# A change to a kernel

A Trainium2 kernel in Tile. Each change is traced through the code before it is run; then its result is given, and at the end why.

## The inputs

From the reference program:

~~~python
kernel_name = 'mk_conv_attn_hybrid_d2_conv_nchw256_99c4c0'
~~~

The reference program's inputs, by name, type and shape:

~~~text
x: float32 [2, 256, 48, 48]
L0_conv_Wq: float32 [256, 256]
L0_conv_bq: float32 [256]
L0_conv_Wk: float32 [256, 256]
L0_conv_bk: float32 [256]
L0_conv_Wv: float32 [256, 256]
L0_conv_bv: float32 [256]
L0_conv_Wp: float32 [64, 2]
L0_conv_bp: float32 [64]
L0_conv_Wfc: float32 [2304, 256]
L0_conv_w1: float32 [256, 1, 3, 3]
L0_conv_w2: float32 [256, 1, 3, 3]
L0_conv_rate1: float32 []
L0_conv_rate2: float32 []
L1_attn_W_in: float32 [1160, 256]
L1_attn_conv_w: float32 [640, 4]
L1_attn_conv_b: float32 [640]
L1_attn_dt_bias: float32 [8]
L1_attn_A_log: float32 [8]
L1_attn_Dp: float32 [8]
L1_attn_gnorm_w: float32 [512]
L1_attn_norm_w: float32 [256]
L1_attn_W_out: float32 [256, 512]
L1_ffn_Wg: float32 [256, 8]
L1_ffn_bg: float32 [8]
L1_ffn_W1: float32 [8, 256, 1024]
L1_ffn_b1: float32 [8, 1024]
L1_ffn_W2: float32 [8, 1024, 256]
L1_ffn_b2: float32 [8, 256]
~~~

## The kernel

This version passes the check below. Parts that the changes do not touch are left out, as marked.

~~~python
from contextlib import ExitStack
import numpy as np
import concourse.bass as bass
import concourse.tile as tile
from concourse import mybir
from concourse._compat import with_exitstack
F32 = mybir.dt.float32
I32 = mybir.dt.int32
AF = mybir.ActivationFunctionType
ALU = mybir.AluOpType
AX = mybir.AxisListType
P = 128
B, C, H, W = 2, 256, 48, 48
N = H * W
NH = C // P
HD = 64
PAD = 3
HP = H + 2 * PAD
QR, QC = 8, 16
KR, KC = QR + 2 * PAD, QC + 2 * PAD
# ... lines 21 to 27 stand in the diff
NM = CONV // P
ZH = DI // 2
ZG = ZH + SH
XBC = 2 * ZG
DPROJ = XBC + CONV
NJ = 3
TB = NJ * P
NBLK = N // TB
GRP = 6
E, HID = 8, 1024
NHC = HID // P
TR = 256
CAP = B * N
PART = CAP + TR
NT = 2 * B * N // TR + E - 1
NROWS = E * PART + (E - 1) * TR
XW = C + E + 1
WCOL = NH * HID + NHC * C + NHC + C + E
F32_EPS = float(np.finfo(np.float32).eps)
# ... lines 47 to 53 stand in the diff
    _n += _k
NVEC = _n
# ... lines 56 to 62 stand in the diff
NROW = _n
_CST = {}
_n = 0
for _name, _k in (
    ("ident", P), ("le", P), ("gt", P), ("group", P), ("amask", NKEY), ("rank", E),
    ("base", E), ("thr", CAP // TR), ("tri", E * E), ("tid", NT), ("part", 1),
):
    _CST[_name] = (_n, _n + _k)
    _n += _k
NCST = _n
def bcast(ap, axis, shape):
    return ap.unsqueeze(axis).to_broadcast(shape)
def together(*streams):
    streams = list(streams)
    while streams:
        for s in list(streams):
            if next(s, StopIteration) is StopIteration:
                streams.remove(s)
        yield
def interleave(*streams):
    for _ in together(*streams):
        pass
class Kernel:
    def __init__(self, ctx, tc, ins, out):
        self.ctx, self.tc, self.nc = ctx, tc, tc.nc
        self.ins, self.out = ins, out
    def pool(self, name, bufs, ctx=None, **kw):
        return (ctx or self.ctx).enter_context(self.tc.tile_pool(name=name, bufs=bufs, **kw))
    def bank(self):
        return self.ps.tile([P, 512], F32, tag="bank", name="bank")
    def banks(self):
        return self.ps2.tile([P, 2, 512], F32, tag="banks", name="banks")
    def setup(self):
        nc, ins = self.nc, self.ins
        self.ps = self.pool("ps", 4, space=bass.MemoryType.PSUM)
        self.ps2 = self.pool("ps2", 2, space=bass.MemoryType.PSUM)
        self.const = const = self.pool("const", 1)
        self.small = self.pool("small", 4)
        cst = const.tile([P, NCST], F32, name="cst")
        nc.sync.dma_start(cst, ins["cst"])
        vec = const.tile([P, NVEC], F32, name="vec")
        nc.sync.dma_start(vec, ins["vec"])
        row = const.tile([P, NROW], F32, name="row")
        nc.sync.dma_start(row, ins["row"].to_broadcast([P, NROW]))
        self.c = {k: cst[:, a:b] for k, (a, b) in _CST.items()}
# ... lines 108 to 111 left out
        nc.vector.memset(self.half, -0.5)
        self.ones = const.tile([P, P], F32, name="ones")
        nc.vector.memset(self.ones, 1.0)
    def rsqrt(self, out, in_, eps, scale=1.0):
        nc = self.nc
        k = in_.shape[-1]
        t = self.small.tile([P, k], F32, tag=f"rs{k}", name="rs")
        nc.vector.tensor_scalar(t, in_, scale, eps, ALU.mult, ALU.add)
        nc.gpsimd.tensor_tensor(out, t, self.half[:, :k], ALU.pow)
    def layer0(self, ctx):
# ... lines 122 to 152 stand in the diff
        st = self.small.tile([P, 6, 6], F32, tag="gst", name="gst")
        for i in range(6):
            nc.vector.bn_stats(st[:, i, :], x[:, i * 384 : (i + 1) * 384])
        mv = self.small.tile([P, 2], F32, tag="gmv", name="gmv")
        nc.vector.bn_aggr(mv, st)
        ps = self.bank()
        nc.tensor.matmul(ps[:, 0:1], lhsT=self.c["group"], rhs=mv[:, 0:1], start=True, stop=True)
        mean = self.small.tile([P, 1], F32, tag="gmean", name="gmean")
        nc.vector.tensor_copy(mean, ps[:, 0:1])
        d = self.small.tile([P, 1], F32, tag="gd", name="gd")
        nc.vector.tensor_sub(d, mv[:, 0:1], mean)
        vd = self.small.tile([P, 1], F32, tag="gvd", name="gvd")
        nc.vector.scalar_tensor_tensor(vd, d, d, mv[:, 1:2], ALU.mult, ALU.add)
        ps = self.bank()
# ... lines 167 to 173 stand in the diff
        )
        mid = slice(PAD, PAD + H)
        for j in range(PAD):
            nc.gpsimd.tensor_copy(xp[:, mid, j : j + 1], xp[:, mid, 2 * PAD - j : 2 * PAD - j + 1])
            lo, hi = PAD + W + j, PAD + W - 2 - j
            nc.gpsimd.tensor_copy(xp[:, mid, lo : lo + 1], xp[:, mid, hi : hi + 1])
# ... lines 180 to 308 stand in the diff
                for i, (kr, nr) in enumerate(KCH):
                    nk = nr * KC
                    nc.tensor.matmul(
                        po[j * HD : (j + 1) * HD, :P], lhsT=val[:nk, i, a * HD : (a + 1) * HD], rhs=pt[:nk, j, i, :],
# ... lines 313 to 319 stand in the diff
        win = wts.tile([P, NH, DPROJ], F32, name="win")
        nc.sync.dma_start(win, ins["W_in"].rearrange("(h p) o -> p h o", p=P))
        wout = wts.tile([P, DI // P, C + E], F32, name="wout")
        nc.sync.dma_start(wout[:, :, :C], ins["W_out"].rearrange("(h p) o -> p h o", p=P))
        na = wts.tile([P, SH], F32, name="na")
        nc.scalar.activation(na, r["A_log"], AF.Exp)
        nc.vector.tensor_scalar(na, na, -1.0, None, ALU.mult)
        sw = wts.tile([P, E], F32, name="sw")
        self.l1 = dict(win=win, wout=wout, na=na, sw=sw)
    def scale_weights(self):
        nc, l1, v = self.nc, self.l1, self.v
        wg = [l1["win"][:, k, ZG + ZH : XBC] for k in range(NH)]
        ps = self.bank()
        for k in range(NH):
            nc.tensor.matmul(ps[:, :E], lhsT=self.ones, rhs=wg[k], start=k == 0, stop=k == NH - 1)
        nc.vector.tensor_copy(l1["sw"], ps[:, :E])
# ... lines 336 to 342 stand in the diff
            ps = self.bank()
            for k in range(NH):
                nc.tensor.transpose(ps[:, k * P : (k + 1) * P], w[:, k * P : (k + 1) * P], self.ident)
            nc.scalar.copy(turned, self.halves(ps[:, :C]))
            ps = self.bank()
            for k in range(NH):
                nc.tensor.matmul(ps[:, :E], lhsT=turned[:, k, :], rhs=wg[k], start=k == 0, stop=k == NH - 1)
            nc.vector.tensor_copy(l1["wout"][:, m, C:], ps[:, :E])
    def transposes(self, out, pieces, engine=None):
        nc = self.nc
        ps = self.bank()
        n = 0
        for piece in pieces:
            k = piece.shape[0]
            nc.tensor.transpose(ps[: piece.shape[-1], n : n + k], piece, self.ident[:k, :k])
            n += k
        (engine or nc.scalar.copy)(out, ps[:, :n])
    def halves(self, ap):
        return ap.rearrange("p (k q) -> p k q", k=NH)
    def residual(self, c):
        b, j = divmod(c, NBLK * NJ)
# ... lines 364 to 367 left out
    def mamba(self, ctx):
        self.m = self.pool("m", 2, ctx)
        self.blocks, self.chunks = {}, {}
        nblk, nchunk = B * NBLK, B * NBLK * NJ
# ... lines 372 to 376 left out
        gate = iter(())
        for step in range(-NJ * 2, nchunk + 4):
            for p in reversed(range(len(front))):
                k, r = divmod(step + len(front) - 1 - p, NJ)
                if r == 0 and 0 <= k < nblk:
                    front[p](k)
                    next(gate, None)
            for stage, lag in stages:
                c = step - lag
                if 0 <= c < nchunk:
                    if stage == self.out_stage and c in starts:
                        self.group = dict(first=c, n=groups[starts.index(c)])
                    stage(c)
                next(gate, None)
            done = step - 3
            if done in starts[1:] or done == nchunk:
                for _ in gate:
                    pass
                gate = self.gate(self.group)
        for _ in gate:
            pass
    def norms(self, k):
        nc, small = self.nc, self.small
        b, blk = divmod(k, NBLK)
        t = self.m.tile([P, NJ, C], F32, tag="t", name="t", bufs=2)
        st = small.tile([P, NJ, 6], F32, tag="lst", name="lst")
        mv = small.tile([P, NJ, 2], F32, tag="lmv", name="lmv")
        for j in range(NJ):
            cols = slice(blk * TB + j * P, blk * TB + (j + 1) * P)
            self.transposes(t[:, j, :], [self.x[b][:, h, cols] for h in range(NH)])
# ... lines 407 to 416 left out
        nc.vector.tensor_scalar(rs1, rs, 1.0, None, ALU.add)
# ... lines 418 to 431 left out
        nc.vector.tensor_tensor(msw, bcast(mean, 2, [P, NJ, E]), bcast(self.l1["sw"], 1, [P, NJ, E]), ALU.mult)
        self.blocks[k] = dict(t=t, kap=kap, msw=msw)
    def project_0(self, k):
        nc, block = self.nc, self.blocks[k]
        t = block.pop("t")
# ... lines 437 to 439 left out
        else:
            nc.vector.tensor_copy(xn[:, :, 0:3], self.blocks[k - 1]["xn"][:, :, TB:])
# ... lines 442 to 444 left out
        block["bc"] = self.m.tile([P, TB], F32, tag="bc", name="bc", bufs=3)
        for m in range(2):
            self.convolve(block, m)
    def project_1(self, k):
        nc, block = self.nc, self.blocks[k]
# ... lines 450 to 454 left out
        ct = block["ct"] = self.m.tile([DS, TB], F32, tag="ct", name="ct", bufs=3)
        nc.sync.dma_start(ct, bc[DS:P, :])
    def convolve(self, block, m):
        nc = self.nc
        xn, win = block["xn"], self.l1["win"]
        ps = self.bank()
        self.project(ps[:, : TB + 3], lambda k: win[:, k, XBC + m * P : XBC + (m + 1) * P], lambda k: xn[:, k, :])
        wc = self.v["conv_w"][:, 4 * m : 4 * m + 4]
        out = block["xc"][:, m, :] if m < NM - 1 else block["bc"]
        nc.scalar.activation(
            out, ps[:, 3 : TB + 3], AF.Identity, bias=self.v["conv_b"][:, m : m + 1], scale=wc[:, 3:4]
        )
        for i in range(3):
            nc.vector.scalar_tensor_tensor(out, ps[:, i : i + TB], wc[:, i : i + 1], out, ALU.mult, ALU.add)
    def gates(self, block, j):
        nc = self.nc
        xn, win = block["xn"], self.l1["win"]
        cols = slice(3 + j * P, 3 + (j + 1) * P)
        ps = self.banks()
        for h in range(2):
            self.project(
                ps[:, h, :ZG], lambda k: xn[:, k, cols], lambda k: win[:, k, h * ZG : (h + 1) * ZG]
            )
        z = block["z", j] = self.m.tile([P, DI], F32, tag="z", name="z", bufs=7)
        nc.scalar.activation(z.rearrange("p (h q) -> p h q", h=2), ps[:, :, :ZH], AF.Silu)
        if j == 0:
            block["dt"] = self.small.tile([P, NJ, SH], F32, tag="dt", name="dt")
            block["gp"] = self.small.tile([P, NJ, E], F32, tag="gp", name="gp")
        nc.vector.tensor_tensor(block["dt"][:, j, :], ps[:, 0, ZH:ZG], self.r["dt_bias"], ALU.add)
        nc.vector.scalar_tensor_tensor(
            block["gp"][:, j, :], ps[:, 1, ZH:ZG], block["kap"][:, j : j + 1], block["msw"][:, j, :],
            ALU.mult, ALU.add,
        )
    def gates_0(self, k):
        for j in range(2):
            self.gates(self.blocks[k], j)
    def gates_1(self, k):
        nc, block = self.nc, self.blocks[k]
# ... lines 493 to 495 left out
        a = block["a"] = self.small.tile([P, NJ, SH], F32, tag="a", name="a")
        nc.vector.tensor_tensor(a, dt, bcast(self.l1["na"], 1, [P, NJ, SH]), ALU.mult)
    def sums(self, k):
        nc, small, block = self.nc, self.small, self.blocks[k]
        n = NJ * SH
        a = block["a"].rearrange("p j s -> p (j s)")
        ps = self.bank()
# ... lines 503 to 505 left out
        ex = block["ex"] = small.tile([P, 2, NJ, SH], F32, tag="ex", name="ex")
        nc.scalar.activation(ex.rearrange("p i j s -> p (i j s)"), ps[:, : 2 * n], AF.Exp)
        et = block["et"] = small.tile([DS, NJ, SH], F32, tag="et", name="et")
        nc.scalar.activation(et.rearrange("p j s -> p (j s)"), ps[:DS, 2 * n : 3 * n], AF.Exp)
    def softplus(self, x):
        nc, small = self.nc, self.small
        e, w, c = (small.tile([P, NJ, SH], F32, tag=f"sp{k}", name=f"sp{k}") for k in range(3))
        nc.vector.tensor_scalar(e, x, -1.0, None, ALU.mult)
        nc.vector.tensor_tensor(e, e, x, ALU.min)
        nc.scalar.activation(e, e, AF.Exp)
# ... lines 516 to 525 left out
    def token_stage(self, c):
        nc, hp = self.nc, self.hp
        block, j = self.blocks[c // NJ], c % NJ
        cols = slice(j * P, (j + 1) * P)
# ... lines 530 to 549 left out
        nc.gpsimd.tensor_tensor(hp(y), hp(xt), bcast(self.r["Dp"], 2, wide), ALU.mult)
    def decay_stage(self, c):
        nc, ch = self.nc, self.chunks[c]
        block, cols, al = ch["block"], ch["cols"], ch.pop("al")
# ... lines 554 to 568 left out
        block, j, y = ch["block"], ch["j"], ch["y"]
# ... lines 570 to 584 left out
    def y_stage(self, c):
        nc, ch = self.nc, self.chunks[c]
        mt, xd, y = ch.pop("mt"), ch.pop("xd"), ch["y"]
        py = self.bank()
        for s in range(SH):
            cols = slice(s * HD, (s + 1) * HD)
            nc.tensor.matmul(py[:, cols], lhsT=mt[:, s, :], rhs=xd[:, cols], start=True, stop=True)
        nc.vector.tensor_add(y, py, y)
        nc.gpsimd.tensor_mul(y, y, ch["block"]["z", ch["j"]])
        sq = self.m.tile([P, DI], F32, tag="sq", name="sq", bufs=1)
        ss = self.small.tile([P, 1], F32, tag="ss", name="ss")
        nc.scalar.activation(sq, y, AF.Square, accum_out=ss)
# ... lines 597 to 607 left out
        block, yt, rg = ch["block"], ch["yt"], ch["rg"]
# ... lines 609 to 612 left out
        ps = self.bank()
# ... lines 614 to 626 left out
    def gate(self, group):
        nc, small = self.nc, self.small
        n, first = group["n"], group["first"]
        shape = [P, n, E]
# ... lines 631 to 641 left out
        nc.vector.tensor_tensor(lg, lg, bcast(self.r["bg"], 1, shape), ALU.add)
# ... lines 643 to 654 left out
        def first_max(name, x):
            top, oh, pick = new(f"top{name}"), new(f"oh{name}", E), new(f"pick{name}")
# ... lines 657 to 672 left out
        ps = self.bank()
        flat = cnt.rearrange("p j e -> p (j e)")
        nc.tensor.matmul(ps[:, 0 : n * E], lhsT=self.c["le"], rhs=flat, start=True, stop=True)
        nc.tensor.matmul(ps[:, n * E : 2 * n * E], lhsT=self.ones, rhs=flat, start=True, stop=True)
        nc.vector.tensor_scalar(sm, e, 1.0, None, ALU.add)
        nc.vector.reciprocal(sm, sm)
        nc.vector.tensor_tensor(w, oh2, bcast(e, 2, shape), ALU.mult)
        nc.vector.tensor_add(w, oh1, w)
        nc.vector.tensor_tensor(u2[:, :n, C : C + E], w, bcast(sm, 2, shape), ALU.mult)
        yield
        place = new("place", E)
        for i in range(n):
            nc.vector.tensor_add(place[:, i, :], ps[:, i * E : (i + 1) * E], self.taken)
            nc.vector.tensor_add(self.taken, ps[:, (n + i) * E : (n + i + 1) * E], self.taken)
            if i == 2:
                yield
        rowf, rows = new("rowf", 2), new("rows", 2, dtype=I32)
        for k, oh in enumerate((oh1, oh2)):
            nc.vector.tensor_tensor(oh, oh, place, ALU.mult)
            nc.vector.tensor_reduce(rowf[:, :, k], oh, AX.X, ALU.add)
        nc.vector.tensor_copy(rows, rowf)
        for i in range(n):
            for k in range(2):
                put = nc.gpsimd.indirect_dma_start(
                    self.xs, bass.IndirectOffsetOnAxis(ap=rows[:, i, k : k + 1], axis=0), u2[:, i, :], None
                )
                self.tc.declare_no_dep(put.ins, group="rows", reason="every row of the table is written once")
                self.tc.add_to_no_dep_group("rows", put.ins)
            yield
    def plan(self):
        nc, small = self.nc, self.small
        n, k, tri, tid = P, CAP // TR, self.c["tri"], self.c["tid"]
        rows = small.tile([n, E], F32, tag="prows", name="prows", bufs=1)
        nc.vector.tensor_sub(rows, self.taken, self.c["base"])
        full = small.tile([n, E, k], F32, tag="pfull", name="pfull", bufs=1)
        nc.vector.tensor_tensor(full, bcast(rows, 2, [n, E, k]), bcast(self.c["thr"], 1, [n, E, k]), ALU.is_gt)
        tiles = small.tile([n, E], F32, tag="ptiles", name="ptiles", bufs=1)
        nc.vector.tensor_reduce(tiles, full, AX.X, ALU.add)
        nc.vector.tensor_scalar(tiles, tiles, 1.0, None, ALU.max)
        sums = small.tile([n, E, E], F32, tag="psums", name="psums", bufs=1)
        nc.vector.tensor_tensor(sums, bcast(tiles, 1, [n, E, E]), tri.rearrange("p (a b) -> p a b", a=E), ALU.mult)
        end = small.tile([n, E], F32, tag="pend", name="pend", bufs=1)
        nc.vector.tensor_reduce(end, sums, AX.X, ALU.add)
        shape = [n, NT, E]
        done = small.tile(shape, F32, tag="pdone", name="pdone", bufs=1)
        nc.vector.tensor_tensor(done, bcast(tid, 2, shape), bcast(end, 1, shape), ALU.is_ge)
        which = small.tile([n, NT], F32, tag="pwhich", name="pwhich", bufs=1)
        nc.vector.tensor_reduce(which, done, AX.X, ALU.add)
        nc.vector.tensor_tensor(done, done, bcast(end, 1, shape), ALU.mult)
        begin = small.tile([n, NT], F32, tag="pbegin", name="pbegin", bufs=1)
# ... lines 723 to 725 left out
        nc.vector.scalar_tensor_tensor(begin, which, float(PART), begin, ALU.mult, ALU.add)
        nc.vector.tensor_scalar(which, which, float(E - 1), float(P), ALU.min, ALU.mult)
        where = small.tile([n, 2, NT], I32, tag="pwhere", name="pwhere", bufs=1)
        ends = small.tile([n, E], I32, tag="pends", name="pends", bufs=1)
        nc.vector.tensor_scalar(ends, self.taken, 1.0, None, ALU.add)
        nc.vector.tensor_copy(where[:, 0, :], begin)
        nc.vector.tensor_copy(where[:, 1, :], which)
        return where, ends
    def value(self, ap, engines, most):
        loads, v = self.nc.values_load_multi_w_load_instructions(
            ap, engines, min_val=0, max_val=most, bass_reorder=False,
            skip_runtime_bounds_check_because="plan() computes it from counts that sum to 2 B N",
# ... lines 738 to 741 left out
    def expert_rows(self, rows):
        return rows.rearrange("(j p) c -> p j c", p=P)
    def experts(self, ctx):
        nc, ins = self.nc, self.ins
        hp = self.pool("eh", 2, ctx)
        ew = self.pool("ew", 2, ctx)
        where, ends = self.plan()
        sp = [mybir.EngineType.SP]
        shape = [P, TR // P, E]
        fetched, turned, hidden = {}, {}, {}
        def fill(e):
            row = self.value(ends[0:1, e : e + 1], sp, NROWS - TR)
            put = self.tc.keep_in_program_order(
                nc.sync.dma_start(
                    self.expert_rows(self.xs[bass.ds(row, TR), :]), bcast(self.none, 1, [P, TR // P, XW])
                )
            )
            self.tc.declare_no_dep(put.ins, group="fill", reason="every part of the table has its own")
            self.tc.add_to_no_dep_group("fill", put.ins)
        def fetch(i):
            x = hp.tile([P, TR // P, XW], F32, tag="ex", name="ex", bufs=3)
# ... lines 763 to 766 left out
            row = self.value(where[0:1, 0, i : i + 1], sp, NROWS - TR)
            part = self.value(where[0:1, 1, i : i + 1], sp, (E - 1) * P)
            nc.sync.dma_start(x, self.expert_rows(self.xs[bass.ds(row, TR), :]))
            wt = ew.tile([P, WCOL], F32, tag="wt", name="wt")
            self.tc.keep_in_program_order(nc.sync.dma_start(wt, ins["We"][bass.ds(part, P), :]))
            fetched[i] = x, wt
        def turn(i):
            x, wt = fetched[i]
            xt = hp.tile([P, NH, TR], F32, tag="ext", name="ext")
            self.transposes(
                xt.rearrange("p k q -> p (k q)"),
                [x[:, j, k * P : (k + 1) * P] for k in range(NH) for j in range(TR // P)], nc.vector.tensor_copy,
            )
            own = hp.tile(shape, F32, tag="own", name="own")
            nc.vector.tensor_tensor(own, x[:, :, C : C + E], bcast(wt[:, WCOL - E :], 1, shape), ALU.mult)
            weight = hp.tile([P, TR // P], F32, tag="weight", name="weight")
            nc.vector.tensor_reduce(weight, own, AX.X, ALU.add)
            turned[i] = xt, weight
        def up(i):
            xt, wt = turned[i][0], fetched[i][1]
            w1 = wt[:, : NH * HID].rearrange("p (k o) -> p k o", k=NH)
            b1 = wt[:, WCOL - C - NHC - E : WCOL - C - E]
            hid = hidden[i] = hp.tile([P, NHC, TR], F32, tag="hid", name="hid")
            for c in range(NHC):
                ps = self.bank()
                for k in range(NH):
                    nc.tensor.matmul(
                        ps[:, :TR], lhsT=w1[:, k, c * P : (c + 1) * P], rhs=xt[:, k, :],
                        start=k == 0, stop=k == NH - 1,
                    )
                nc.scalar.activation(hid[:, c, :], ps[:, :TR], AF.Gelu, bias=b1[:, c : c + 1])
        def down(i):
            (x, wt), weight, hid = fetched.pop(i), turned.pop(i)[1], hidden.pop(i)
            w2 = wt[:, NH * HID : NH * HID + NHC * C].rearrange("p (k o) -> p k o", k=NHC)
            b2 = wt[:, WCOL - C - E : WCOL - E]
            y = hp.tile([P, TR // P, C], F32, tag="ey", name="ey")
            for j in range(TR // P):
                po = self.ps2.tile([P, 2, 512], F32, tag="banks", name="po")[:, 0, :C]
                for c in range(NHC):
                    nc.tensor.matmul(
                        po, lhsT=hid[:, c, j * P : (j + 1) * P], rhs=w2[:, c, :], start=c == 0, stop=c == NHC - 1
                    )
                nc.vector.tensor_add(y[:, j, :], po, b2)
                nc.vector.tensor_scalar(y[:, j, :], y[:, j, :], weight[:, j : j + 1], None, ALU.mult)
                token = x[:, j, XW - 1 :].bitcast(I32)
                nc.gpsimd.indirect_dma_start(
                    self.acc, bass.IndirectOffsetOnAxis(ap=token, axis=0), y[:, j, :], None, compute_op=ALU.add
# ... lines 814 to 816 left out
        turn(0)
# ... lines 818 to 820 left out
        for i in range(NT):
            up(i)
            if i + 1 < NT:
                turn(i + 1)
# ... lines 825 to 827 left out
        blocks = []
        for g in range(B * NBLK):
            t = hp.tile([P, NJ, C], F32, tag="t", name="t", bufs=B * NBLK)
            nc.sync.dma_start(t, self.acc[g * TB : (g + 1) * TB, :].rearrange("(j p) c -> p j c", p=P))
            blocks.append(t)
        for g, t in enumerate(blocks):
            b, blk = divmod(g, NBLK)
            for k in range(NH):
                o = hp.tile([P, TB], F32, tag="o", name="o", bufs=6)
                self.transposes(
                    o, [t[:, j, k * P : (k + 1) * P] for j in range(NJ)], (nc.scalar.copy, nc.vector.tensor_copy)[k]
                )
                nc.sync.dma_start(self.out[b, k * P : (k + 1) * P, blk * TB : (blk + 1) * TB], o)
    def run(self):
        nc = self.nc
        self.setup()
        xpool = self.pool("x", 1)
        self.x = [xpool.tile([P, NH, N], F32, name=f"x{b}") for b in range(B)]
        for b in range(B):
            for h in range(NH):
# ... lines 848 to 853 stand in the diff
        nc.sync.dma_start(self.acc[B * N :, :], self.none[:, :C])
        nc.vector.tensor_scalar(self.none[:, XW - 1 :].bitcast(I32), self.c["part"], float(B * N), None, ALU.add)
        for i in range(E - 1):
            rows = self.xs[E * PART + i * TR : E * PART + (i + 1) * TR, :]
            nc.sync.dma_start(self.expert_rows(rows), bcast(self.none, 1, [P, TR // P, XW]))
        with ExitStack() as l0:
            self.layer0(l0)
        up = self.pool("route", 1)
        self.taken = up.tile([P, E], F32, name="taken")
        nc.vector.tensor_copy(self.taken, self.c["base"])
        self.first_weights = self.pool("ew0", 1).tile([P, WCOL], F32, name="wt")
        nc.sync.dma_start(self.first_weights, self.ins["We"][0:P, :])
# ... lines 866 to 868 left out
            self.experts(ffn)
@with_exitstack
def tile_kernel(ctx, tc, ins, out):
    Kernel(ctx, tc, ins, out).run()
def _constants():
    i = np.arange(P)
    le = (i[:, None] <= i[None, :]).astype(np.float32)
    group = np.where(i[:, None] // 8 == i[None, :] // 8, np.float32(1 / 8), np.float32(0)).astype(np.float32)
    q, key = np.arange(QR * QC), np.arange(NKEY)
# ... lines 878 to 884 stand in the diff
             "base": np.tile(np.arange(E, dtype=np.float32) * PART - 1, (P, 1)),
             "thr": np.tile(np.arange(CAP // TR, dtype=np.float32) * TR, (P, 1)),
             "tri": np.tile(np.tril(np.ones((E, E), np.float32)).reshape(1, -1), (P, 1)),
             "part": np.arange(P, dtype=np.float32)[:, None],
# ... lines 889 to 897 stand in the diff
    at = lambda k: i["L1_attn_" + k]
    ff = lambda k: i["L1_ffn_" + k]
# ... lines 900 to 906 stand in the diff
    rows = lambda a: a.reshape(E, -1, P, a.shape[-1]).transpose(0, 2, 1, 3).reshape(E, P, -1)
    experts = np.concatenate(
        [rows(ff("W1")), rows(ff("W2")), ff("b1").reshape(E, NHC, P).transpose(0, 2, 1),
# ... lines 910 to 916 stand in the diff
    z, xbc, dt = w[:, :DI], w[:, DI : DI + CONV], w[:, DI + CONV :]
    w_in = np.concatenate([z[:, :ZH], dt, z[:, ZH:], ff("Wg"), xbc], axis=1)
# ... lines 919 to 925 stand in the diff
        "row": np.concatenate([row[k] for k in _ROW])[None, :],
        **_constants(),
    }
    return {k: np.ascontiguousarray(a) for k, a in out.items()}
def kernel(**inputs):
    import concourse.bacc as bacc
    from concourse.bass_utils import run_bass_kernel_spmd
    arrays = _arrays(inputs)
    nc = bacc.Bacc("TRN2", target_bir_lowering=False, num_devices=1)
    ins = {
        k: nc.dram_tensor(f"in_{k}", a.shape, mybir.dt.from_np(a.dtype), kind="ExternalInput").ap()
        for k, a in arrays.items()
    }
    out = nc.dram_tensor("out", (B, C, N), F32, kind="ExternalOutput").ap()
    with tile.TileContext(nc) as tc:
        tile_kernel(tc, ins, out)
    r = run_bass_kernel_spmd(nc, [{f"in_{k}": a for k, a in arrays.items()}], core_ids=[0])
    return r.results[0]["out"].reshape(B, C, H, W)
~~~

## The check

Each version is built for the chip and then run in the instruction-level simulator with its race detector on. The run must end, and the outputs must be finite and agree with the reference within bounds. A version can fail by a data race, a semaphore race, a deadlock, NaN or inf, wrong values, a read of memory that it has not written, or a refusal by the build. The simulator fills memory that was never written with NaN and refuses most reads of bytes that still belong to an earlier tile. Tile gives a tile its slot at its first write; tiles of one tag take their slots in the order in which the code first writes them, while other ready work may be reordered; a deadlock over slots is found when the kernel is built.

## Change 1, to the kernel above

~~~diff
--- before.py
+++ after.py
@@ -21,7 +21,10 @@
 NKEY = KR * KC
 KCH = ((0, 5), (5, 5), (10, 4))
 NRB, NCB = H // QR, W // QC
-NATT = 3
+NBQ = NRB * NCB
+KG = 9
+VR = 18
+CR = 24
 NEG = -3.0e38
 DI, DS, SH = 512, 64, 8
 CONV = DI + 2 * DS
@@ -47,7 +50,7 @@
 _VEC = {}
 _n = 0
 for _name, _k in (
-    ("bq", NH), ("bk", NH), ("bp", 1), ("w1", NH * 9), ("w2", NH * 9), ("norm_w", NH),
+    ("bq", NH), ("bk", NH), ("bv", NH), ("bp", 1), ("w1", NH * 9), ("w2", NH * 9), ("norm_w", NH),
     ("gnorm_w", DI // P), ("conv_w", NM * 4), ("conv_b", NM),
 ):
     _VEC[_name] = (_n, _n + _k)
@@ -56,7 +59,7 @@
 _ROW = {}
 _n = 0
 for _name, _k in (
-    ("bv", C), ("dt_bias", SH), ("A_log", SH), ("Dp", SH), ("bg", E), ("rate1", 1), ("rate2", 1),
+    ("dt_bias", SH), ("A_log", SH), ("Dp", SH), ("bg", E), ("rate1", 1), ("rate2", 1),
 ):
     _ROW[_name] = (_n, _n + _k)
     _n += _k
@@ -122,31 +125,77 @@
         nc, ins, v, r = self.nc, self.ins, self.v, self.r
         wts = self.pool("l0w", 1, ctx)
         self.xpp = self.pool("xpp", 1, ctx)
-        self.att = self.pool("att", NATT, ctx)
+        self.att = self.pool("att", 3, ctx)
         w = {}
         for k in ("Wq", "Wk", "Wv"):
             w[k] = wts.tile([P, NH, C], F32, name=k)
             nc.scalar.dma_start(w[k], ins[k].rearrange("(h p) o -> p h o", p=P))
-        wp = wts.tile([2, P], F32, name="wp")
+        wp = wts.tile([1, 2, P], F32, name="wp")
         nc.scalar.dma_start(wp, ins["Wp"])
-        pos = self.xpp.tile([2, HP, HP], F32, tag="kp0", name="pos")
-        nc.scalar.dma_start(pos, ins["pos"].rearrange("a (r c) -> a r c", r=HP))
+        pos = wts.tile([1, 2, HP], F32, name="pos")
+        nc.scalar.dma_start(pos, ins["pos"])
         bq8 = wts.tile([P, NH], F32, name="bq8")
-        nc.vector.tensor_scalar(bq8, v["bq"], HD ** -0.5, None, ALU.mult)
+        nc.vector.tensor_scalar(bq8, v["bq"], -(HD ** -0.5), None, ALU.mult)
         bkp = wts.tile([P, NH], F32, name="bkp")
         nc.vector.tensor_scalar(bkp, v["bk"], v["bp"], None, ALU.add)
         w2r = wts.tile([P, NH * 9], F32, name="w2r")
         nc.vector.tensor_scalar(w2r, v["w2"], r["rate2"], None, ALU.mult)
-        pe = wts.tile([P, HP, HP], F32, name="pe")
-        for g in range(6):
-            ps = self.bank()
-            nc.tensor.matmul(ps[:, : 9 * HP], lhsT=wp, rhs=pos[:, 9 * g : 9 * g + 9, :], start=True, stop=True)
-            nc.scalar.copy(pe[:, 9 * g : 9 * g + 9, :], ps[:, : 9 * HP].rearrange("p (r c) -> p r c", r=9))
-        self.l0 = dict(w, bq8=bq8, bkp=bkp, w2r=w2r, pe=pe)
+        bv1 = wts.tile([P, NH], F32, name="bv1")
+        nc.vector.tensor_scalar(bv1, v["bv"], r["rate1"], None, ALU.mult)
+        nc.gpsimd.tensor_scalar(w["Wv"], w["Wv"], r["rate1"], None, ALU.mult)
+        pcol = wts.tile([P, HP], F32, name="pcol")
+        ps = self.bank()
+        nc.tensor.matmul(ps[:, :HP], lhsT=wp[:, 0, :], rhs=pos[:, 0, :], start=True, stop=True)
+        nc.vector.tensor_copy(pcol, ps[:, :HP])
+        self.l0 = dict(w, bq8=bq8, bkp=bkp, w2r=w2r, bv1=bv1, pcol=pcol, wp=wp, pos=pos)
+        self.kp = [self.xpp.tile([P, HP, HP], F32, name=f"kp{h}") for h in range(NH)]
+        self.xp, self.q, self.att_blocks = {}, {}, {}
+        self.copied = [0] * B
+        nblk = B * NBQ
+        late = {}
         for b in range(B):
-            self.layer0_image(b)
+            at = b * NBQ
             if b == 0:
-                self.scale_weights()
+                self.group_norm(b, 0)
+                self.group_norm(b, 1)
+                for g in range(2):
+                    self.keys(b, g)
+                self.queries(b, 0)
+                pairs = [[0, 1, 2, 3]] + [[2 * n + 4, 2 * n + 5] for n in range(4)]
+                for n, some in enumerate(pairs):
+                    late.setdefault(n, []).extend((self.values, b, p) for p in some)
+            else:
+                for h in range(NH):
+                    late.setdefault(at - 15 + h, []).append((self.group_norm, b, h))
+                for p in range(12):
+                    late.setdefault(at - 12 + p, []).append((self.values, b, p))
+                for g in range(2):
+                    late.setdefault(at - 8 + 3 * g, []).append((self.keys, b, g))
+                late.setdefault(at - 2, []).append((self.queries, b, 0))
+            for rb in range(1, NRB):
+                late.setdefault(at + NCB * rb - 2, []).append((self.queries, b, rb))
+                if rb < NRB - 1:
+                    late.setdefault(max(0, at + NCB * rb - 4), []).append((self.keys, b, rb + 1))
+        late.setdefault(8, []).append((self.scale_weights,))
+        convs = {}
+        for step in range(nblk + 3):
+            b, i = divmod(step, NBQ)
+            if b < B and i == 0:
+                conv = convs[b] = self.conv_steps(b)
+            ops = iter(range(4 if step < nblk else 0))
+            def tap():
+                if next(ops, None) is not None:
+                    next(conv, None)
+            for stage, lag in ((self.mix, 3), (self.turn, 2), (self.weigh, 1), (self.score, 0)):
+                if 0 <= step - lag < nblk:
+                    stage(step - lag, tap)
+            for what, *args in late.pop(step, ()):
+                what(*args)
+            for _ in range(4):
+                tap()
+            if i == NBQ - 1:
+                for _ in conv:
+                    pass
     def group_norm(self, b, h):
         nc = self.nc
         x = self.x[b][:, h, :]
@@ -167,7 +216,7 @@
         nc.tensor.matmul(ps[:, 0:1], lhsT=self.c["group"], rhs=vd, start=True, stop=True)
         rstd = self.small.tile([P, 1], F32, tag="grstd", name="grstd")
         self.rsqrt(rstd, ps[:, 0:1], 1e-5)
-        xp = self.xpp.tile([P, HP, HP], F32, tag=f"xp{h}", name=f"xp{h}")
+        xp = self.xpp.tile([P, HP, HP], F32, tag=f"xp{h}", name=f"xp{h}", bufs=2)
         nc.vector.tensor_scalar(
             xp[:, PAD : PAD + H, PAD : PAD + W], x.rearrange("p (r c) -> p r c", r=H),
             mean, rstd, ALU.subtract, ALU.mult,
@@ -180,129 +229,154 @@
         for j in range(PAD):
             nc.gpsimd.tensor_copy(xp[:, j, :], xp[:, 2 * PAD - j, :])
             nc.gpsimd.tensor_copy(xp[:, PAD + H + j, :], xp[:, PAD + H - 2 - j, :])
-        return xp
-    def conv_steps(self, b, xp):
+        self.xp[b, h] = xp
+    def conv_steps(self, b):
         nc = self.nc
         def taps(o, i, w, off, first):
-            for k in sorted(range(9), key=lambda k: k != 4):
-                di, dj = k // 3 - 1, k % 3 - 1
-                r0, r1 = max(0, -di), min(H, H - di)
-                c0, c1 = max(0, -dj), min(W, W - dj)
-                src = i[:, off + r0 + di : off + r1 + di, off + c0 + dj : off + c1 + dj]
-                dst = o[:, r0:r1, c0:c1]
-                if first and k == 4:
-                    nc.vector.tensor_scalar(dst, src, w[:, k : k + 1], None, ALU.mult)
-                else:
-                    nc.vector.scalar_tensor_tensor(dst, src, w[:, k : k + 1], dst, ALU.mult, ALU.add)
-                if k not in (0, 4):
+            for top in range(0, H, CR):
+                for k in sorted(range(9), key=lambda k: k != 4):
+                    di, dj = k // 3 - 1, k % 3 - 1
+                    r0, r1 = max(top, -di), min(top + CR, H - di)
+                    c0, c1 = max(0, -dj), min(W, W - dj)
+                    src = i[:, off + r0 + di : off + r1 + di, off + c0 + dj : off + c1 + dj]
+                    dst = o[:, r0:r1, c0:c1]
+                    if first and k == 4:
+                        nc.vector.tensor_scalar(dst, src, w[:, k : k + 1], None, ALU.mult)
+                    else:
+                        nc.vector.scalar_tensor_tensor(dst, src, w[:, k : k + 1], dst, ALU.mult, ALU.add)
                     yield
+                if first:
+                    nc.scalar.activation(o[:, top : top + CR, :], o[:, top : top + CR, :], AF.Relu)
         for h in range(NH):
             cols = slice(9 * h, 9 * h + 9)
             hid = self.att.tile([P, H, W], F32, tag="hid", name="hid", bufs=1)
-            yield from taps(hid, xp[h], self.v["w1"][:, cols], PAD, True)
-            nc.scalar.activation(hid, hid, AF.Relu)
+            yield from taps(hid, self.xp[b, h], self.v["w1"][:, cols], PAD, True)
             x = self.x[b][:, h, :].rearrange("p (r c) -> p r c", r=H)
             yield from taps(x, hid, self.l0["w2r"][:, cols], 0, False)
-    def layer0_image(self, b):
+    def queries(self, b, rb):
         nc, l0 = self.nc, self.l0
-        xp = [self.group_norm(b, h) for h in range(NH)]
-        q, kp = [], []
+        q = self.q[b, rb] = self.att.tile([P, NH, NCB, QR * QC], F32, tag="q", name="q", bufs=2)
+        rows = slice(PAD + rb * QR, PAD + (rb + 1) * QR)
         for h in range(NH):
-            qh = self.xpp.tile([P, NRB, NCB, QR * QC], F32, tag=f"q{h}", name=f"q{h}")
-            for rb in range(NRB):
-                ps = self.bank()
-                rows = slice(PAD + rb * QR, PAD + (rb + 1) * QR)
-                for k in range(NH):
-                    nc.tensor.matmul(
-                        ps[:, : QR * W], lhsT=l0["Wq"][:, k, h * P : (h + 1) * P],
-                        rhs=xp[k][:, rows, PAD : PAD + W], start=k == 0, stop=k == NH - 1,
-                    )
-                for cb in range(NCB):
-                    nc.scalar.activation(
-                        qh[:, rb, cb, :].rearrange("p (r c) -> p r c", r=QR),
-                        ps[:, : QR * W].rearrange("p (r c) -> p r c", r=QR)[:, :, cb * QC : (cb + 1) * QC],
-                        AF.Identity, bias=l0["bq8"][:, h : h + 1], scale=HD ** -0.5,
-                    )
-            q.append(qh)
-            kh = self.xpp.tile([P, HP, HP], F32, tag=f"kp{h}", name=f"kp{h}")
-            for g in range(6):
-                ps = self.bank()
-                for k in range(NH):
-                    nc.tensor.matmul(
-                        ps[:, : 9 * HP], lhsT=l0["Wk"][:, k, h * P : (h + 1) * P],
-                        rhs=xp[k][:, 9 * g : 9 * g + 9, :], start=k == 0, stop=k == NH - 1,
-                    )
-                nc.vector.scalar_tensor_tensor(
-                    kh[:, 9 * g : 9 * g + 9, :].rearrange("p r c -> p (r c)"), ps[:, : 9 * HP],
-                    l0["bkp"][:, h : h + 1],
-                    l0["pe"][:, 9 * g : 9 * g + 9, :].rearrange("p r c -> p (r c)"), ALU.add, ALU.add,
-                )
-            kp.append(kh)
-        def blocks(first):
-            for i in range(first, NRB * NCB, NATT):
-                yield from self.attend(b, i // NCB, i % NCB, xp, q, kp)
-        interleave(*[blocks(i) for i in range(NATT)], self.conv_steps(b, xp))
-    def attend(self, b, rb, cb, xp, q, kp):
-        nc, l0, att = self.nc, self.l0, self.att
-        r0, c0 = rb * QR, cb * QC
-        win = att.tile([P, NH, NKEY], F32, tag="win", name="win")
-        for k in range(NH):
-            nc.gpsimd.tensor_copy(
-                win[:, k, :].rearrange("p (r c) -> p r c", r=KR), xp[k][:, r0 : r0 + KR, c0 : c0 + KC]
-            )
-        val = att.tile([P, len(KCH), C], F32, tag="val", name="val")
-        for i, (kr, nr) in enumerate(KCH):
             ps = self.bank()
-            nk = nr * KC
             for k in range(NH):
                 nc.tensor.matmul(
-                    ps[:nk, :C], lhsT=win[:, k, kr * KC : (kr + nr) * KC], rhs=l0["Wv"][:, k, :],
+                    ps[:, : QR * W], lhsT=l0["Wq"][:, k, h * P : (h + 1) * P],
+                    rhs=self.xp[b, k][:, rows, PAD : PAD + W], start=k == 0, stop=k == NH - 1,
+                )
+            for cb in range(NCB):
+                nc.scalar.activation(
+                    q[:, h, cb, :].rearrange("p (r c) -> p r c", r=QR),
+                    ps[:, : QR * W].rearrange("p (r c) -> p r c", r=QR)[:, :, cb * QC : (cb + 1) * QC],
+                    AF.Identity, bias=l0["bq8"][:, h : h + 1], scale=-(HD ** -0.5),
+                )
+    def keys(self, b, g):
+        nc, l0 = self.nc, self.l0
+        rows = slice(KG * g, KG * (g + 1))
+        shape = [P, KG, HP]
+        for h in range(NH):
+            ps = self.bank()
+            for k in range(NH):
+                nc.tensor.matmul(
+                    ps[:, : KG * HP], lhsT=l0["Wk"][:, k, h * P : (h + 1) * P], rhs=self.xp[b, k][:, rows, :],
+                    start=k == 0, stop=False,
+                )
+            nc.tensor.matmul(
+                ps[:, : KG * HP], lhsT=l0["wp"][:, 1, :], rhs=bcast(l0["pos"][:, 1, rows], 2, [1, KG, HP]),
+                start=False, stop=True,
+            )
+            nc.vector.scalar_tensor_tensor(
+                self.kp[h][:, rows, :], ps[:, : KG * HP].rearrange("p (r c) -> p r c", r=KG),
+                l0["bkp"][:, h : h + 1], bcast(l0["pcol"], 1, shape), ALU.add, ALU.add,
+            )
+    def values(self, b, pair):
+        nc, npos, p0 = self.nc, HP * HP, 2 * P * pair
+        flat = [self.xp[b, h].rearrange("p r c -> p (r c)") for h in range(NH)]
+        raster = self.vraster[b]
+        parts = [(p, min(P, npos - p)) for p in range(p0, min(p0 + 2 * P, npos), P)]
+        ps = self.bank()
+        for i, (p, n) in enumerate(parts):
+            for k in range(NH):
+                nc.tensor.matmul(
+                    ps[:n, i * C : (i + 1) * C], lhsT=flat[k][:, p : p + n], rhs=self.l0["Wv"][:, k, :],
                     start=k == 0, stop=k == NH - 1,
                 )
-            nc.vector.tensor_tensor(val[:nk, i, :], ps[:nk, :C], self.r["bv"][:nk, :], ALU.add)
-        prob = att.tile([P, 4, NKEY], F32, tag="prob", name="prob")
+        out = self.att.tile([P, 2, C], F32, tag="vout", name="vout", bufs=2)
+        if len(parts) == 2 and parts[1][1] == P:
+            nc.scalar.copy(out.rearrange("p i c -> p (i c)"), ps)
+            nc.sync.dma_start(raster[p0 : p0 + 2 * P, :].rearrange("(i p) c -> p i c", p=P), out)
+        else:
+            for i, (p, n) in enumerate(parts):
+                nc.scalar.copy(out[:n, i, :], ps[:n, i * C : (i + 1) * C])
+                nc.sync.dma_start(raster[p : p + n, :], out[:n, i, :])
+        while self.copied[b] < HP and (self.copied[b] + VR) * HP <= p0 + 2 * P:
+            rows = slice(self.copied[b], self.copied[b] + VR)
+            for cb in range(NCB):
+                nc.sync.dma_start(
+                    self.vtab[b, cb].rearrange("(r c) d -> r c d", c=KC)[rows],
+                    raster.rearrange("(r c) d -> r c d", c=HP)[rows, cb * QC : cb * QC + KC, :],
+                )
+            self.copied[b] += VR
+    def score(self, c, tap):
+        nc = self.nc
+        b, i = divmod(c, NBQ)
+        rb, cb = divmod(i, NCB)
+        r0, c0 = rb * QR, cb * QC
+        prob = self.att.tile([P, 4, NKEY], F32, tag="prob", name="prob")
         top = self.small.tile([P, 4], F32, tag="top", name="top")
         for h in range(NH):
             ps = self.banks()
             for j in range(2):
                 rows = slice(j * HD, (j + 1) * HD)
                 nc.tensor.matmul(
-                    ps[:, j, :NKEY], lhsT=q[h][rows, rb, cb, :], rhs=kp[h][rows, r0 : r0 + KR, c0 : c0 + KC],
-                    start=True, stop=True,
+                    ps[:, j, :NKEY], lhsT=self.q[b, rb][rows, h, cb, :],
+                    rhs=self.kp[h][rows, r0 : r0 + KR, c0 : c0 + KC], start=True, stop=True,
                 )
             for j in range(2):
                 a = 2 * h + j
                 nc.vector.tensor_tensor_reduce(
-                    prob[:, a, :], ps[:, j, :NKEY], self.c["amask"], 1.0, NEG, ALU.add, ALU.max, top[:, a : a + 1]
+                    prob[:, a, :], ps[:, j, :NKEY], self.c["amask"], 1.0, -NEG, ALU.add, ALU.min, top[:, a : a + 1]
                 )
-        yield
-        ntop = self.small.tile([P, 4], F32, tag="ntop", name="ntop")
-        nc.vector.tensor_scalar(ntop, top, -1.0, None, ALU.mult)
+            tap()
+        self.att_blocks[c] = dict(prob=prob, top=top, b=b, rb=rb, cb=cb)
+    def weigh(self, c, tap):
+        nc, block = self.nc, self.att_blocks[c]
+        prob, top = block["prob"], block["top"]
         den = self.small.tile([P, 4], F32, tag="den", name="den")
         for a in range(4):
             nc.scalar.activation(
-                prob[:, a, :], prob[:, a, :], AF.Exp, bias=ntop[:, a : a + 1], accum_out=den[:, a : a + 1]
+                prob[:, a, :], prob[:, a, :], AF.Exp, bias=top[:, a : a + 1], scale=-1.0,
+                accum_out=den[:, a : a + 1],
             )
         rden = self.small.tile([P, 4], F32, tag="rden", name="rden")
         nc.vector.reciprocal(rden, den)
-        nc.vector.tensor_scalar(rden, rden, self.r["rate1"], None, ALU.mult)
         for a in range(4):
-            nc.vector.tensor_scalar(prob[:, a, :], prob[:, a, :], rden[:, a : a + 1], None, ALU.mult)
-        yield
+            nc.scalar.mul(prob[:, a, :], prob[:, a, :], rden[:, a : a + 1])
+        val = block["val"] = self.att.tile([P, len(KCH), C], F32, tag="val", name="val")
+        for i, (kr, nr) in enumerate(KCH):
+            nk, first = nr * KC, (block["rb"] * QR + kr) * KC
+            nc.sync.dma_start(val[:nk, i, :], self.vtab[block["b"], block["cb"], first : first + nk, :])
+    def turn(self, c, tap):
+        nc, block = self.nc, self.att_blocks[c]
+        prob = block.pop("prob")
+        full, last = KCH[0][1] * KC, KCH[-1][1] * KC
         for h in range(NH):
-            pt = att.tile([P, 2, len(KCH), P], F32, tag="pt", name="pt")
-            ps, last = self.banks(), KCH[-1][1] * KC
+            pt = block["pt", h] = self.att.tile([P, 2, len(KCH), P], F32, tag="pt", name="pt", bufs=4)
+            ps = self.banks()
             for i, (kr, nr) in enumerate(KCH):
                 for j in range(2):
                     nc.tensor.transpose(
                         ps[: nr * KC, j, i * P : (i + 1) * P], prob[:, 2 * h + j, kr * KC : (kr + nr) * KC], self.ident
                     )
-            full = KCH[0][1] * KC
             nc.scalar.copy(
                 pt[:full, :, :2, :].rearrange("p j i q -> p j (i q)"), ps[:full, :, : 2 * P],
             )
             nc.scalar.copy(pt[:last, :, 2, :], ps[:last, :, 2 * P : 3 * P])
-            yield
+    def mix(self, c, tap):
+        nc, block = self.nc, self.att_blocks.pop(c)
+        val, b, r0, c0 = block["val"], block["b"], block["rb"] * QR, block["cb"] * QC
+        for h in range(NH):
+            pt = block["pt", h]
             po = self.bank()
             for j in range(2):
                 a = 2 * h + j
@@ -313,7 +387,10 @@
                         start=i == 0, stop=i == len(KCH) - 1,
                     )
             x = self.x[b][:, h, :].rearrange("p (r c) -> p r c", r=H)[:, r0 : r0 + QR, c0 : c0 + QC]
-            nc.vector.tensor_tensor(x, po[:, :P].rearrange("p (r c) -> p r c", r=QR), x, ALU.add)
+            nc.vector.scalar_tensor_tensor(
+                x, po[:, :P].rearrange("p (r c) -> p r c", r=QR), self.l0["bv1"][:, h : h + 1], x, ALU.add, ALU.add
+            )
+            tap()
     def mamba_weights(self):
         nc, ins, r = self.nc, self.ins, self.r
         wts = self.pool("l1w", 1)
@@ -336,7 +413,7 @@
         for k in range(NH):
             for w in (l1["win"][:, k, : ZG + ZH], l1["win"][:, k, XBC:]):
                 nc.gpsimd.tensor_scalar(w, w, v["norm_w"][:, k : k + 1], None, ALU.mult)
-        turned = self.att.tile([P, NH, P], F32, tag="win", name="turned")
+        turned = self.att.tile([P, NH, P], F32, tag="turned", name="turned", bufs=1)
         for m in range(DI // P):
             w = l1["wout"][:, m, :C]
             nc.gpsimd.tensor_scalar(w, w, v["gnorm_w"][:, m : m + 1], None, ALU.mult)
@@ -848,6 +925,8 @@
                 nc.sync.dma_start(self.x[b][:, h, :], self.ins["x"][b, h * P : (h + 1) * P, :])
         self.mamba_weights()
         self.xs = nc.dram_tensor("xs", (NROWS, XW), F32).ap()
+        self.vraster = nc.dram_tensor("vraster", (B, HP * HP, C), F32).ap()
+        self.vtab = nc.dram_tensor("vtab", (B, NCB, HP * KC, C), F32).ap()
         self.acc = nc.dram_tensor("acc", (B * N + P, C), F32).ap()
         self.none = self.const.tile([P, XW], F32, name="none")
         nc.gpsimd.memset(self.none, 0.0)
@@ -878,7 +957,7 @@
     dr = key[None, :] // KC - q[:, None] // QC
     dc = key[None, :] % KC - q[:, None] % QC
     near = (dr >= 0) & (dr <= 2 * PAD) & (dc >= 0) & (dc <= 2 * PAD)
-    amask = np.where(near, np.float32(0), np.float32(NEG))
+    amask = np.where(near, np.float32(0), np.float32(-NEG))
     rank = np.tile(np.arange(E, 0, -1, dtype=np.float32), (P, 1))
     parts = {"ident": np.eye(P, dtype=np.float32), "le": le, "gt": np.ascontiguousarray(1 - le), "group": group,
              "amask": amask, "rank": rank,
@@ -889,9 +968,8 @@
              "tid": np.tile(np.arange(NT, dtype=np.float32), (P, 1))}
     cst = np.concatenate([parts[k] for k in _CST], axis=1).astype(np.float32)
     lin = np.linspace(-1.0, 1.0, W, dtype=np.float32)
-    loc = np.stack([np.tile(lin[None, :], (H, 1)), np.tile(lin[:, None], (1, W))])
-    pos = np.pad(loc, ((0, 0), (PAD, PAD), (PAD, PAD)), mode="reflect").reshape(2, HP * HP)
-    return {"cst": cst, "pos": np.ascontiguousarray(pos)}
+    pos = np.stack([np.pad(lin, PAD, mode="reflect")] * 2)[None]
+    return {"cst": cst, "pos": pos}
 def _arrays(i):
     i = {k: np.asarray(a) for k, a in i.items()}
     l0 = lambda k: i["L0_conv_" + k]
@@ -900,7 +978,7 @@
     cols = lambda a: a.reshape(-1, P).T
     taps = lambda a, k: a.reshape(-1, P, k).transpose(1, 0, 2).reshape(P, -1)
     vec = {
-        "bq": cols(l0("bq")), "bk": cols(l0("bk")), "bp": cols(np.tile(l0("bp"), 2)),
+        "bq": cols(l0("bq")), "bk": cols(l0("bk")), "bv": cols(l0("bv")), "bp": cols(np.tile(l0("bp"), 2)),
         "w1": taps(l0("w1"), 9), "w2": taps(l0("w2"), 9), "norm_w": cols(at("norm_w")),
         "gnorm_w": cols(at("gnorm_w")), "conv_w": taps(at("conv_w"), 4), "conv_b": cols(at("conv_b")),
     }
@@ -910,7 +988,7 @@
          np.broadcast_to(ff("b2")[:, None, :], (E, P, C)),
          np.broadcast_to(np.eye(E, dtype=np.float32)[:, None, :], (E, P, E))], axis=2)
     row = {
-        "bv": l0("bv"), "dt_bias": at("dt_bias"), "A_log": at("A_log"), "Dp": at("Dp"), "bg": ff("bg"),
+        "dt_bias": at("dt_bias"), "A_log": at("A_log"), "Dp": at("Dp"), "bg": ff("bg"),
         "rate1": l0("rate1").reshape(1), "rate2": l0("rate2").reshape(1),
     }
     w = at("W_in").T
@@ -919,7 +997,7 @@
     out = {
         "x": i["x"].reshape(B, C, N),
         "Wq": l0("Wq").T, "Wk": l0("Wk").T, "Wv": l0("Wv").T,
-        "Wp": np.tile(l0("Wp").T, (1, 2)),
+        "Wp": np.tile(l0("Wp").T, (1, 2))[None],
         "W_in": w_in, "W_out": at("W_out").T,
         "We": experts.reshape(E * P, WCOL),
         "vec": np.concatenate([vec[k] for k in _VEC], axis=1),
~~~

### Trace

**1. Diff inventory.**
- Constants: NBQ=18, KG=9, VR=18 and CR=24 arrive; `NATT` goes. `bv` moves from the row table to the vec table.
- layer0: `wp` becomes [1,2,128], `pos` becomes [1,2,54], `pe` becomes `pcol` [128,54]. `Wv` is scaled in place, and the scheduling is by step with a `late` table.
- group_norm: `xp{h}` gets bufs=2 and the tile is stored in `self.xp`.
- conv_steps: bands of 24 rows.
- New methods: queries, keys, values, score, weigh, turn, mix. Tags q(2), vout(2), prob(3), val(3), pt(4), hid(1), turned(1).
- DRAM: `vraster`, `vtab`. Host: positive mask, smaller `pos`, reshaped `Wp`.

**2. New names and shapes.** `Wp` on the host is [2,64] transposed, tiled to [2,128], then `[None]`, giving [1,2,128] as the tile expects. `pos` is two copies of a padded 54-vector, [1,2,54]. H equals W, so one vector serves both axes. `vraster` and `vtab` are made in `run` before `self.layer0(l0)`. `r["bv"]` was read only in the removed `attend`, among the printed lines. `kp{h}` follows the naming form of `x{b}`. All names resolve.

**3. Position term.** The old sum was Wp[0]·column + Wp[1]·row. The new `pcol` is Wp[0] times the column coordinate, broadcast over nine rows. The row part is a K=1 matmul with `bcast(l0["pos"][:, 1, rows], 2, [1, KG, HP])`, constant along columns, inside the group opened by `start=k == 0` and closed by `stop=True`. The output is 9·54=486 fp32, inside one bank. Could the K=1 matmul meet the K=128 ones as a different row tile in one bank? The Trainium skill's PSUM page warns of concurrent writes from different row tiles; a K=128 matmul occupies every row group, including that of the K=1 matmul at partition 0, so no disjoint tile can run beside it.

**4. Signs.** q carries −1/8 in both `scale` and `bq8`, so PSUM holds −s. The mask adds 0 or 3e38, which stays below 3.4e38. The min from an initial 3e38 gives top = −max s. Then `scale=-1.0, bias=top` gives exp(s − max); masked keys give exp of about −3e38, which is 0. `den` sums at least one 1.

**5. rate1 and bv.** Probabilities sum to 1, so rate1·(PV + bv) equals P(rate1·V) + rate1·bv. `Wv` is multiplied by rate1 in SBUF on GpSimd, and `bv1` is [P,NH] with channel h·128+p, matching po rows j·64 of half h. `scalar_tensor_tensor` in mix has one PSUM tensor input, `po`; the other is `x` in SBUF, so the one-PSUM-input rule holds.

**6. Are keys present before score, and is image 0 kept long enough?** Image 0: g=0,1 come before the loop, g=2 at max(0,−1)=0, then g=3,4,5 at steps 2,5,8. Score rb=1 (step 3) reads rows 8–21 and needs g≤2. rb=2 (step 6) reads 16–29 and needs g=3. rb=3 (step 9) needs g=4, and rb=4 (step 12, row 45) needs g=5.
Image 1 overwrites rows 0–8 at step 10 (last image-0 reader is rb=1, step 5) and rows 9–17 at step 13 (last reader rb=2, step 8). Rows 18–26 follow at step 17; score(17), reading 40–53, was emitted first, and rb=3 ended at step 11. The later writes at 20, 23 and 26 follow all image-0 scores and precede readers rb=2,3,4 at 24, 27 and 30. Emission order is right, so the dependencies derived from it are right.

**7. Queries, two slots.** (0,2) at step 4 reuses (0,0), last read in score(2). (1,0) at step 16 reuses (0,4), last read in score(14). (1,1) at 19 reuses (0,5), last read in score(17). (1,5) at step 31 precedes score(33). No slot cycle arises.

**8. Values through DRAM.** 2916 positions make pairs 0..11; pair 11 starts at 2816 with one part of n=100, taking the `else` branch, so `vout` is read only where written. The two parts of a full pair share a bank, but the first group is complete before the second `start`, which clears bits and leaves data.
Copies fire when 972≤1024 (pair 3), 1944≤2048 (pair 7), 2916≤3072 (pair 11). Image 0: steps 0, 2, 4. weigh(0) at step 1 loads rows 0–13; weigh(3) at step 4 loads 8–21; weigh(9) at step 10 loads 24–37. All are covered. Image 1's pairs run at steps 6..17 after `group_norm` at 3 and 4; weigh(18) comes at step 19.
Column windows end at 32+22=54. The last load ends at (40+14)·22=1188, exactly HP·KC.
Is the DRAM chain ordered? The DMA page says sharing a queue does not order two DMAs; a completion wait is needed. Tile's access history supplies one per tensor, and the existing code's explicit `declare_no_dep` on `xs` exists because DRAM edges are otherwise made. No such exemption is put on the new tensors.

**9. Pipeline slots.** Each step emits mix(s−3), turn(s−2), weigh(s−1), score(s). prob(c) is last read by turn(c) before score(c+2) allocates: within three. val(c) is loaded at c+1 and read at c+3: within three. pt takes two per block and the previous pair is consumed by mix just before turn: four suffice. `top` has four slots and needs two. PSUM remains 4+2·2=8 banks. val rows 88–109 of chunk 2 and the matching pt rows are never read, since both operands slice `:nk`.

**10. Convolution bands.** top=0, di=−1 gives rows 1–23; top=24 gives 24–47, so every tap covers the same rows as before. Tap k=4 initialises the whole band first. Relu on a band follows its nine taps, and the second convolution starts after both Relus. There are 4·18=72 yields per image against 4 taps in 18 steps, and the drain at i=17 finishes the generator. x[1] is normalised at steps 3 and 4, before its convolution or mix writes it.

**11. Space.** layer0 pieces per partition, before: xp, kp and q 65,088, pe 11,664, wp 512, att 49,824, sum 127,088. After: xp and kp 69,984, q 6,144, vout 4,096, prob 14,784, val 9,216, pt 12,288, hid 9,216, turned 1,024, small weights about 1.7 KB, minus 1,016 of tables: about 127.4 KB. Growth is some 0.3 KB; the full total cannot be formed from the printed lines.

**12. Weighing.** The riskiest new access is the value load from `vtab`, written by copies that themselves read `vraster`; the placement in step 8 puts every writer earlier, and tracked DRAM dependencies order them. The remaining doubts are builder acceptance of the min reduction, the zero-step moving operand and `scalar.mul` with a [P,1] factor. No fault was found; the forecast is a pass.

Verdict before the run: it passes the check (chance of passing: 84 in 100).

### Result

The version passed the check. It also gave the right result on a Trainium2 chip.

## Why change 1 passed

A near version read memory that it had not written, or went out of bounds:

~~~text
RuntimeError: Attempt to read data for sbuf tensor kp0_140 (id: 28) accessed memory that's partially uninitialized
~~~

From that version to this one:

~~~diff
--- before.py
+++ after.py
@@ -176,5 +176,5 @@
                 late.setdefault(at + NCB * rb - 2, []).append((self.queries, b, rb))
                 if rb < NRB - 1:
-                    late.setdefault(at + NCB * rb - 1 - NCB * (rb > 0), []).append((self.keys, b, rb + 1))
+                    late.setdefault(max(0, at + NCB * rb - 4), []).append((self.keys, b, rb + 1))
         late.setdefault(8, []).append((self.scale_weights,))
         convs = {}
~~~

The easiest place to break was the filling of `kp` for image 0. `score` reads 14 rows from `rb * QR`, while `keys` writes nine rows per group. Groups 0 and 1 are written before the loop; block row 1, from step 3, reads rows 8–21, so it needs group 2 (rows 18–26).

That group is queued by `late.setdefault(max(0, at + NCB * rb - 4), [])`. With at=0 and rb=1 the sum is −1, and `max(0, ...)` moves it to step 0. The near version's `at + NCB * rb - 1 - NCB * (rb > 0)` equals the same sum for every rb from 1, but without the clamp. Key −1 is never met by `late.pop(step, ())`, since steps start at 0, so group 2 of image 0 was never emitted. The first block to read its rows is c=3, h=0, where rows 8–17 are written and 18–21 are not. This fits the message's "partially uninitialized" on `kp0_140`; that block 3 is the reader is likely, as the message names no instruction.

The rule comes from the check and the message: most reads of never-written bytes are refused, as this one was. All other `keys` keys are 2 or more and identical in both versions. The value path also holds: its copies are emitted at steps 0, 2 and 4 for image 0 and at 9, 13 and 17 for image 1, ahead of the loads.

The trace in hindsight. The forecast was right. Step 6 decided it: "g=2 at max(0,−1)=0" is exactly the entry the near version lost, and its later steps 2, 5, 8 and 17, 20, 23, 26 recount correctly. Step 12 nevertheless named `vtab` as riskiest and passed over this clamp.

Step 9's "needs two" for `top` is false: weigh(c) is emitted before score(c+1), so one slot would suffice. The byte sums of step 11 recount to 127,088 before and 127,416 after.

Step 8's DRAM ordering rests on an inference from `declare_no_dep`; the pass supports it. The result also settles step 12's doubts: the min reduction, the broadcast moving operand and `scalar.mul` with a per-partition factor were accepted, and the space fitted.

To carry over. When work is queued under computed step numbers and popped by a loop from 0, evaluate the smallest key for the first image. An entry with a negative key is silently dropped, and the tile rows it should write are then read unwritten.
